# A change to a kernel

A Trainium2 kernel in raw Bass. Each change is traced through the code before it is run; then its result is given, and at the end why.

## The inputs

From the reference program:

~~~python
kernel_name = 'mk_flamingo_gated_d1_seqx_r4_4e4fe0'
~~~

The reference program's inputs, by name, type and shape:

~~~text
x: float32 [2, 1024, 256]
ctx_768: float32 [2, 64, 192]
g_xattn: float32 [1]
g_ffn: float32 [1]
L0_xattn_g_x: float32 [256]
L0_xattn_b_x: float32 [256]
L0_xattn_g_c: float32 [192]
L0_xattn_b_c: float32 [192]
L0_xattn_Wq: float32 [256, 1024]
L0_xattn_Wk: float32 [192, 1024]
L0_xattn_Wv: float32 [192, 1024]
L0_xattn_Wo: float32 [1024, 256]
L0_ffn_router_w: float32 [256, 8]
L0_ffn_router_b: float32 [8]
L0_ffn_w1: float32 [8, 256, 512]
L0_ffn_b1: float32 [8, 512]
L0_ffn_w2: float32 [8, 512, 256]
L0_ffn_b2: float32 [8, 256]
L0_ffn_sw1: float32 [2, 256, 512]
L0_ffn_sb1: float32 [2, 512]
L0_ffn_sw2: float32 [2, 512, 256]
L0_ffn_sb2: float32 [2, 256]
~~~

## The kernel

This version passes the check below. Parts that the changes do not touch are left out, as marked.

~~~python
import numpy as np
import concourse.bass as bass
from concourse import mybir
from contextlib import ExitStack
F32 = mybir.dt.float32
F32R = mybir.dt.float32r
I32 = mybir.dt.int32
U32 = mybir.dt.uint32
ALU = mybir.AluOpType
ACT = mybir.ActivationFunctionType
AX = mybir.AxisListType
P = 128
BATCH, SEQ, D = 2, 1024, 256
TOK = BATCH * SEQ
NT = TOK // P
TPB = SEQ // P
KD = D // P
H, DH, CTX, CDIM = 16, 64, 64, 192
NPAIR = H // 2
HJ = H * CTX
KC, CK = 2, CDIM // 2
E, S, HID = 8, 2, 512
HC = HID // P
SHC = S * HC
TOPK = 2
SLOT_TILES = TOK * TOPK // P + E - 1
SLOTS = SLOT_TILES * P
SUB = 256
TPS = SUB // P
NSUB = TOK // SUB
EARLY = 6
PAIRS = SHC // 2
BANK = 512
INNER = H * DH
EPS = 1e-5
SCALE = 1.0 / np.sqrt(DH)
BIAS_ROWS = E + S
GROUPS = ((0, 4), (4, 8), (8, NT))
LEAD = 4
ROW = D + 1
GROUP_OUT = 4
COPIES = 3
GAP = 32
def build(nc, x, ctx, g_xattn, g_ffn, g_x, b_x, g_c, b_c, Wq, Wk, Wv, Wo,
          router_w, router_b, w1, b1, w2, b2, sw1, sb1, sw2, sb2, out):
    st = ExitStack()
    with st:
        def sb(name, shape, dt=F32):
            return st.enter_context(nc.sbuf_tensor(name, shape, dt))
        def sem(name):
            return st.enter_context(nc.semaphore(name))
        psum = st.enter_context(nc.psum_tensor("psum", [P, 8 * BANK], F32))
        bank = [psum[:, i * BANK:(i + 1) * BANK] for i in range(8)]
        x_slot = nc.dram_tensor("x_slot", [SLOTS, ROW], F32, kind="Internal").ap()
        y_tok = nc.dram_tensor("y_tok", [TOPK * TOK + SLOTS, D], F32, kind="Internal").ap()
        HT_WORDS, W_WORDS, SW_WORDS = SHC * SUB, E * HC * D, S * KD * HID
        AT_X = 0
        AT_COLS = AT_X + NT * D
        AT_Y = AT_COLS + 2 * KD * SUB
        AT_YT = AT_Y + NT * ROW
        AT_W = AT_YT + KD * TOK
        AT_SW = AT_W + 2 * W_WORDS
        AT_STEP = AT_SW + 4 * SW_WORDS
        AT_W2 = AT_STEP + 2 * SUB * 2 + 2 * HT_WORDS
        END = AT_W2 + W_WORDS
        AT_W2_HI = AT_YT + EARLY * KD * SUB - W_WORDS
        assert AT_W2_HI >= AT_COLS
        ALIGN = 32
        origin = -(-nc.sbuf_base // ALIGN) * ALIGN
        sb("mapped", [P, END])
        def at_words(name, shape, word, dt=F32):
            return nc.alloc_sbuf_tensor_at(name, shape, dt, offset=origin + 4 * word)
        def split(name, shape, hi_word, lo_word):
            return (at_words(name + "_hi", shape, hi_word, F32R), at_words(name + "_lo", shape, lo_word, F32R))
        xs_all = at_words("xs_all", [P, NT, D], AT_X)
        y_all = at_words("y_all", [P, NT, ROW], AT_Y)
        yT = at_words("yT", [P, NT, KD, P], AT_YT)
        A_WORDS = BATCH * KD * HJ
        A = split("A", [P, BATCH, KD, HJ], AT_W, AT_W + A_WORDS)
        VW = split("VW", [P, BATCH, NPAIR, D], AT_W + 2 * A_WORDS, AT_W + 3 * A_WORDS)
        w1_raw = at_words("w1_raw", [P, E, KD, HID], AT_W)
        w1_s = split("w1", [P, E, KD, HID], AT_W + W_WORDS, AT_W)
        w2_raw = at_words("w2_raw", [P, E, HC, D], AT_W2)
        w2_s = split("w2", [P, E, HC, D], AT_W2_HI, AT_W2)
        sw_raw = at_words("sw_raw", [P, 2 * SW_WORDS], AT_SW + 2 * SW_WORDS)
        sw_s = split("sw", [P, 2 * SW_WORDS], AT_SW, AT_SW + 2 * SW_WORDS)
# ... lines 87 to 92 left out
        def row_of(word, specs):
            got = []
            for name, shape, dt in specs:
                got.append(at_words(name, shape, word, dt))
                word += int(np.prod(shape[1:]))
                word = -(-word // 8) * 8
            return got, word
        (ctx_sb, cn, cnT, kbd, wqT), end = row_of(AT_W + 2 * A_WORDS, [
            ("ctx_sb", [P, CDIM], F32), ("cn", [P, CDIM], F32), ("cnT", [P, KC, P], F32),
            ("kbd", [P, NPAIR, BATCH, P], F32), ("wqT", [P, NPAIR, KD, P], F32)])
        assert end <= AT_W + 4 * A_WORDS
        (Eb0, Eb1, half_sum, zbuf, xn_raw, xn_hi, xn_lo, pt_hi, pt_lo, ybuf, yTb, vbd), scratch = row_of(AT_STEP, [
            ("Eb0", [P, H, CTX], F32), ("Eb1", [P, H, CTX], F32), ("half_sum", [P, H, CTX // 2], F32),
# ... lines 106 to 109 left out
        NVEC, NCVEC = SHC + 2 * KD + E * HC, 2 * KC
        PADT, PADE = NT // 2, E // 2
        (zero_row, vec_rows, cvec_rows, b2_rows, st1, ones, before, iota_e_i, iota_tile_i, iota_slot_i, iota_e, iota_tile, iota_slot,
         oh, chosen, run_t0, run_t1, run_e0, run_e1, full_tile, tiles_e, start_e, tot, place, picked, pos_f, passed,
         emap_f, dif, ex, den, mv1, ve1, ra, rq, rb, r1, mx, sm, rinv, lg, v8, i8), end = row_of(scratch, [
             ("zero_row", [P, ROW], F32), ("vec_rows", [NVEC, P], F32), ("cvec_rows", [NCVEC, CK], F32), ("b2_rows", [COPIES * GAP, D], F32),
             ("st1", [P, NT, 6], F32), ("ones", [P, P], F32),
             ("before", [P, P], F32),
             ("iota_e_i", [P, E], I32), ("iota_tile_i", [P, NT], I32), ("iota_slot_i", [P, SLOT_TILES], I32),
             ("iota_e", [P, E], F32), ("iota_tile", [P, NT], F32), ("iota_slot", [P, SLOT_TILES], F32),
             ("oh", [P, TOPK, NT, E], F32), ("chosen", [P, NT, E], F32),
             ("run_t0", [P, PADT + NT, E], F32), ("run_t1", [P, PADT + NT, E], F32),
             ("run_e0", [P, PADE + E], F32), ("run_e1", [P, PADE + E], F32),
             ("full_tile", [P, E, NT], F32), ("tiles_e", [P, E], F32), ("start_e", [P, E], F32),
             ("tot", [P, NT, E], F32), ("place", [P, NT, E], F32), ("picked", [P, TOPK, NT, E], F32),
             ("pos_f", [P, TOPK, NT], F32), ("passed", [P, SLOT_TILES, E - 1], F32), ("emap_f", [P, SLOT_TILES], F32),
             ("dif", [P, NT], F32), ("ex", [P, NT], F32), ("den", [P, NT], F32),
             ("mv1", [P, NT, 2], F32), ("ve1", [P, NT], F32), ("ra", [P, NT], F32), ("rq", [P, NT], F32),
             ("rb", [P, NT], F32), ("r1", [P, NT], F32), ("mx", [P, 2, H], F32), ("sm", [P, 2, H], F32),
             ("rinv", [P, 2, H], F32), ("lg", [P, 2, E], F32), ("v8", [P, 2, 8], F32), ("i8", [P, 2, 8], U32)])
        assert AT_W2 <= scratch and end <= END, (scratch, end, END)
        run_t, run_e = (run_t0, run_t1), (run_e0, run_e1)
        ohp = picked
        def shared_buffers(name, cols_at, stage_at):
            return (split(name + "_cols", [P, TPS, KD, P], cols_at, cols_at + KD * SUB),
                    at_words(name + "_stage", [P, 2, 2, SUB], stage_at),
                    split(name + "_hT", [P, SHC, SUB], stage_at + 4 * SUB, stage_at + 4 * SUB + HT_WORDS))
        early = shared_buffers("early", AT_COLS, AT_STEP)
        late = shared_buffers("late", AT_W + W_WORDS, AT_W + W_WORDS + 2 * KD * SUB)
        y_got = at_words("y_got", [P, TOPK, NT, D], AT_W)
        assert TOPK * NT * D <= W_WORDS and 2 * KD * SUB + 4 * SUB + 2 * HT_WORDS <= W_WORDS
        (xsl, xsT_hi, xsT_lo, hs, hr, hr_hi, hr_lo, ysl), end = row_of(AT_STEP, [
            ("xsl", [P, 2, ROW], F32), ("xsT_hi", [P, KD, P], F32R), ("xsT_lo", [P, KD, P], F32R),
            ("hs", [P, HID], F32), ("hr", [P, HC, P], F32), ("hr_hi", [P, 2, HC, P], F32R),
            ("hr_lo", [P, 2, HC, P], F32R), ("ysl", [P, 2, D], F32)])
        assert end <= AT_W2 and 2 * ROW <= 4 * SUB
        ident = sb("ident", [P, P])
        vec_col, cvec_col = sb("vec_col", [P, NVEC]), sb("cvec_col", [CK, NCVEC])
        sb1_col = vec_col[:, 0:SHC]
        gx_col, bx_col = (vec_col[:, SHC + i * KD:SHC + (i + 1) * KD] for i in range(2))
        gc_col, bc_col = (cvec_col[:, i * KC:(i + 1) * KC] for i in range(2))
        b1_col = vec_col[:, NVEC - E * HC:]
        b1_cur = sb("b1_cur", [P, 2, HC])
        rw_sb = sb("rw_sb", [P, KD, E])
        rb_bc = sb("rb_bc", [P, E])
        bias_rows = sb("bias_rows", [COPIES * GAP, D], F32R)
        gate = sb("gate", [P, 2])
        tg = sb("tg", [P, 2])
        half_tg = sb("half_tg", [P, 1])
        minus_half = sb("minus_half", [P, NT])
        eps_col, warm = sb("eps_col", [P, 1]), sb("warm", [P, 1])
        stc, mvc, vec, rc = sb("stc", [P, 6]), sb("mvc", [P, 2]), sb("vec", [P, 1]), sb("rc", [P, 1])
        st2, mv2, ve2, r2 = sb("st2", [P, 2, 6]), sb("mv2", [P, 2, 2]), sb("ve2", [P, 2]), sb("r2", [P, 2])
        val = sb("val", [P, NT, TOPK])
        idx = sb("idx", [P, NT, TOPK])
        pos = sb("pos", [P, TOPK, NT], I32)
        emap = sb("emap", [P, SLOT_TILES], I32)
        dest = sb("dest", [P, SLOT_TILES], I32)
        spare = sb("spare", [P, SLOT_TILES], I32)
        prob = sb("prob", [P, TOPK, NT])
        wgt = sb("wgt", [P, TOPK, NT])
        comb = sb("comb", [P, NT, BIAS_ROWS])
        comb_cur = sb("comb_cur", [P, 2, TPS, COPIES * GAP])
        bias_w = sb("bias_w", [COPIES * GAP, 2, SUB], F32R)
        ld_ctx, ld_cvec, ld_k, ld_v, ld_o, ld_small, ld_gate, ld_b2 = (
            sem(n) for n in ("ld_ctx", "ld_cvec", "ld_k", "ld_v", "ld_o", "ld_small", "ld_gate", "ld_b2"))
        NX, NQ = 4, 2
        ld_q = [sem(f"ld_q{i}") for i in range(NQ)]
        ld_x = [sem(f"ld_x{i}") for i in range(NX)]
        ld_sw, ld_w1, ld_w2 = (sem(n) for n in ("ld_sw", "ld_w1", "ld_w2"))
# ... lines 180 to 202 left out
        route, chosen_ready, count_psum, dif_ready, ex_ready, pos_ready, routed_all = (
            sem(n) for n in ("route", "chosen_ready", "count_psum", "dif_ready", "ex_ready", "pos_ready", "routed_all"))
        cols_hi, cols_ready, comb_ready, ct_psum, bias_hi, cur_ready, sh_psum, sh_raw, sh_hi, sh_lo, acc_psum, acc_free = (
            sem(n) for n in ("cols_hi", "cols_ready", "comb_ready", "ct_psum", "bias_hi", "cur_ready", "sh_psum", "sh_raw",
                             "sh_hi", "sh_lo", "acc_psum", "acc_free"))
        second_choice, scattered = sem("second_choice"), sem("scattered")
        xsl_loaded = [sem(f"xsl_loaded{i}") for i in range(2)]
        xt_psum, xt_hi, xt_lo, b1_ready, h_psum, h_ready, ht_psum, ht_raw, ht_hi, ht_lo, ye_psum, ye_ready = (
            sem(n) for n in ("xt_psum", "xt_hi", "xt_lo", "b1_ready", "h_psum", "h_ready", "ht_psum", "ht_raw", "ht_hi",
                             "ht_lo", "ye_psum", "ye_ready"))
# ... lines 213 to 222 left out
        def at(t):
            return bass.ds(t, 1)
        def peeled(t):
            return isinstance(t, int)
        STEPS = range(-LEAD, NT + 3)
        LOOP0, LOOP1 = LEAD, NT - LEAD
        TOGETHER = 4
        WQ_BANK, K_BANKS, VEC_BANK = 1, (5, 6), 7
        FOLD_BANK, FOLDS = 1, 8
        FOLD_HALVES = (range(0, FOLDS // 2), range(FOLDS // 2, FOLDS))
        V_BANKS = (6, 7)
        VW_BANKS = (4, 5, 0, 1, 4, 6, 7, 1)
        VW_FIRST = 2
        VW_ORDER = ((0, 0), (0, 2), (1, 0), (1, 2), (0, 4), (0, 6), (1, 4), (1, 6))
        def attention(eng, step, before={}):
            for i in range(STEPS.start, LOOP0):
                if i in before:
                    before[i]()
                step(i, i % 2, lambda t: 0 <= t < NT, i)
            with eng.Fori(0, (LOOP1 - LOOP0) // TOGETHER) as j:
                for u in range(TOGETHER):
                    step(LOOP0 + u + j * TOGETHER, u % 2, lambda t: True, None)
            for i in range(LOOP1, STEPS.stop):
                if i in before:
                    before[i]()
                step(i, i % 2, lambda t: 0 <= t < NT, i)
        SW_PIECES = LOOP1 - LOOP0
        SW_PIECE = 2 * SW_WORDS // SW_PIECES
        SPLIT = 2
        W1_PER = 3
        W1_REST = E - W1_PER * (EARLY - 2 - SPLIT)
        W2_EARLY = (5, 6)
        W2_SPLIT = (*W2_EARLY, 7, 1, 2, 3, 4, 0)
        W2_POOL, W2_DVE = (5, 6, 1, 3), (7, 2, 4, 0)
        W2_BESIDE = {1: 4, 2: 0}
        LATER = (0, 1)
        DELAY = 3
        HALVES = (range(0, PAIRS // 2), range(PAIRS // 2, PAIRS))
        def turn_of(c):
            return c - len(LATER)
        ROUTED0 = 5
        ROUTED1 = SLOT_TILES - 2
        UNROLL = 8
        IN_FLIGHT = 4
        assert (ROUTED1 - ROUTED0) % UNROLL == 0
        assert UNROLL % IN_FLIGHT == 0
        def experts(eng):
            regs = [eng.alloc_register(f"expert{n}") for n in range(IN_FLIGHT)]
            def fetch(s, u):
                eng.load(regs[u % IN_FLIGHT], emap[0:1, at(s)])
            return (lambda u: eng.snap(regs[u % IN_FLIGHT], min_val=0, max_val=E - 1)), fetch
        def routed(eng, step, before={}):
            for s in range(ROUTED0):
                if s in before:
                    before[s]()
                step(s, s % 2, s)
            with eng.Fori(0, (ROUTED1 - ROUTED0) // UNROLL) as j:
                for u in range(UNROLL):
                    step(j * UNROLL + (u + ROUTED0), (u + ROUTED0) % 2, u + ROUTED0)
            for s in range(ROUTED1, SLOT_TILES):
                step(s, s % 2, s)
        PAIRS_OUT = NT // TPS
        POOL_PAIRS = (0, 2, 4)
        VECTOR_PAIRS = [pair for pair in range(PAIRS_OUT) if pair not in POOL_PAIRS]
        LAST = NSUB - 1
        def routed_pair(eng, pair):
            first = pair * TPS
            eng.wait_ge(y_loaded[first // GROUP_OUT], 16 * TOPK)
            eng.wait_ge(acc_free, min(first + TPS, LAST * TPS) + 2)
            return slice(first, first + TPS)
        def store(eng, pair, i, n):
            eng.wait_ge(out_ready[i], (n + 1) * TPS)
            tiles = slice(pair * TPS, (pair + 1) * TPS)
            eng.dma_start(out_rows[:, tiles, :], xs_all[:, tiles, :]).then_inc(out_stored, 16)
        def tiles_before(s, par):
            return (s // 2) * 16 if peeled(s) else (s - par) * 8
        @block.sync
        def _(sp):
            sp.dma_start(ctx_sb[:, :], ctx.rearrange("b j c -> (b j) c")).then_inc(ld_ctx, 16)
            for i in range(NQ):
                piece = slice(i * INNER // NQ, (i + 1) * INNER // NQ)
                sp.dma_start(wq_sb[:, :, piece], Wq[:, piece].rearrange("(k p) n -> p k n", p=P)).then_inc(ld_q[i], 16)
            sp.dma_start(wk_sb[0:CK], Wk.rearrange("(k p) n -> p k n", p=CK)).then_inc(ld_k, 16)
            n = NT // NX
            sp.dma_start(xs_all[:, 0:n, :], x_rows[:, 0:n, :]).then_inc(ld_x[0], 16)
            sp.dma_start(wv_sb[0:CK], Wv.rearrange("(k p) n -> p k n", p=CK)).then_inc(ld_v, 16)
            for i in range(1, NX):
                sp.dma_start(xs_all[:, i * n:(i + 1) * n, :], x_rows[:, i * n:(i + 1) * n, :]).then_inc(ld_x[i], 16)
            sp.dma_start(wo_sb[:, :, :], Wo.rearrange("(c p) n -> p c n", p=P)).then_inc(ld_o, 16)
            sp.dma_start(sw_raw[:, 0:SW_WORDS].rearrange("p (s k n) -> p s k n", s=S, k=KD),
                         sw1.rearrange("s (k p) n -> p s k n", p=P)).then_inc(ld_sw, 16)
            sp.dma_start(sw_raw[:, SW_WORDS:].rearrange("p (m n) -> p m n", m=SHC),
                         sw2.rearrange("s (m p) n -> p (s m) n", p=P)).then_inc(ld_sw, 16)
            sp.dma_start(gate[:, 0:1], g_xattn.partition_broadcast(P)).then_inc(ld_gate, 16)
            sp.dma_start(gate[:, 1:2], g_ffn.partition_broadcast(P)).then_inc(ld_gate, 16)
            sp.dma_start(rw_sb[:, :, :], router_w.rearrange("(k p) e -> p k e", p=P)).then_inc(ld_b2, 16)
            sp.dma_start(rb_bc[:, :], router_b.partition_broadcast(P)).then_inc(ld_b2, 16)
            sp.wait_ge(rows_zeroed, 1)
            for n in range(COPIES):
                sp.dma_start(b2_rows[n * GAP:n * GAP + E, :], b2).then_inc(ld_b2, 16)
                sp.dma_start(b2_rows[n * GAP + E:n * GAP + BIAS_ROWS, :], sb2).then_inc(ld_b2, 16)
            sp.wait_ge(zeros_ready, 2)
            sp.dma_start(x_slot_tiles.rearrange("s p d -> p s d"),
                         zero_row[:, :].unsqueeze(1).broadcast_to([P, SLOT_TILES, ROW])).then_inc(zero_filled, 16)
            sp.wait_ge(o_psum, NT)
            sp.dma_start(w1_raw[:, :, :, :], w1.rearrange("e (k p) n -> p e k n", p=P)).then_inc(ld_w1, 16)
            sp.wait_ge(routed_all, 1)
            sp.wait_ge(pos_ready, 1)
            sp.wait_ge(zero_filled, 16)
            sp.dma_start(w2_raw[:, :, :, :], w2.rearrange("e (m p) n -> p e m n", p=P)).then_inc(ld_w2, 16)
            sp.wait_ge(scattered, 16 * TOPK * NT)
            sp.wait_ge(sh_lo, EARLY * PAIRS)
            for s in range(2):
                sp.dma_start(xsl[:, s, :], x_slot_tiles[s]).then_inc(xsl_loaded[s], 16)
            def load(s, par):
                sp.wait_ge(xt_lo, s - 1)
                sp.dma_start(xsl[:, par, :], x_slot_tiles[at(s)].rearrange("a p d -> p (a d)")
                             ).then_inc(xsl_loaded[par], 16)
            with sp.Fori(0, (SLOT_TILES - 3) // 2) as j:
                for u in range(2):
                    load(j * 2 + (u + 2), u)
            load(SLOT_TILES - 1, (SLOT_TILES - 1) % 2)
            sp.wait_ge(ye_psum, SLOT_TILES)
            sp.wait_ge(y_stored[0], 16 * ((SLOT_TILES + 1) // 2))
            sp.wait_ge(y_stored[1], 16 * (SLOT_TILES // 2))
            for g in range(NT // GROUP_OUT):
                tiles = slice(g * GROUP_OUT, (g + 1) * GROUP_OUT)
                for k in range(TOPK):
                    sp.dma_start(y_got[:, k, tiles, :], y_tok_tiles[:, k, tiles, :]).then_inc(y_loaded[g], 16)
            for n, pair in enumerate(VECTOR_PAIRS):
                store(sp, pair, 1, n)
            sp.wait_ge(out_stored, 16 * NT // TPS)
        @block.gpsimd
        def _(pool):
            nc.gpsimd.memset(minus_half[:, :], -0.5).then_inc(consts_a, 1)
            nc.gpsimd.memset(eps_col[:, :], EPS).then_inc(consts_a, 1)
            nc.gpsimd.memset(ones[:, :], 1.0).then_inc(consts_a, 1)
            pool.wait_ge(consts_a, 3)
            nc.gpsimd.affine_select(out=ident[:, :], in_=ones[:, :], compare_op=ALU.is_equal, fill=0.0, base=0,
                                    pattern=[[-1, P]], channel_multiplier=1).then_inc(consts, 1)
            nc.gpsimd.affine_select(out=before[:, :], in_=ones[:, :], compare_op=ALU.is_gt, fill=0.0, base=0,
                                    pattern=[[1, P]], channel_multiplier=-1).then_inc(consts, 1)
            nc.gpsimd.memset(kbd[:, :, :, :], 0.0).then_inc(kv_zeroed, 1)
            pool.wait_ge(cmv_ready, 1)
            nc.gpsimd.tensor_scalar(vec[:, :], mvc[:, 1:2], EPS, None, ALU.add).then_inc(cve_ready, 1)
            pool.wait_ge(cve_ready, 1)
            nc.gpsimd.tensor_tensor(rc[:, :], vec[:, :], minus_half[:, 0:1], ALU.pow).then_inc(crc_ready, 1)
            nc.gpsimd.memset(vbd[:, :, :, :], 0.0).then_inc(kv_zeroed, 1)
# ... lines 371 to 378 left out
            def twice(group):
                first, end = GROUPS[group]
                g, n = slice(first, end), group * 6
                pool.wait_ge(mv1_ready, end)
                nc.gpsimd.tensor_scalar(ve1[:, g], mv1[:, g, 1], EPS, None, ALU.add).then_inc(r1_step, 1)
                pool.wait_ge(r1_step, n + 1)
# ... lines 385 to 395 left out
            def beside_last():
                pool.wait_ge(kv_psum, 4)
                name_rows(0)
                columns_rest(0)
            twice(0)
            def name_rows(choice):
                return nc.gpsimd.iota(y_all[:, :, D:].bitcast(I32), [[P, NT], [1, 1]], base=choice * TOK,
                                      channel_multiplier=1).then_inc(second_choice, 1)
# ... lines 404 to 436 left out
            def columns_rest(c):
                pool.wait_ge(cols_hi, c + 1)
                nc.gpsimd.tensor_tensor(cols_l[:, :, :, :], yT[:, c * TPS:(c + 1) * TPS, :, :],
                                        cols_h[:, :, :, :].bitcast(F32), ALU.subtract).then_inc(cols_ready, 1)
            attention(pool, step, {-1: lambda: twice(1), NT - 2: beside_last})
            for c in LATER:
                for j in range(PAIRS):
                    pool.wait_ge(sh_hi, c * PAIRS + j + 1)
                    pair = slice(2 * j, 2 * j + 2)
                    nc.gpsimd.tensor_tensor(hT_l[:, pair, :], stage[:, j % 2, :, :], hT_h[:, pair, :].bitcast(F32),
                                            ALU.subtract).then_inc(sh_lo, 1)
                columns_rest(c + 1)
            pool.wait_ge(pos_ready, 1)
# ... lines 450 to 479 left out
        def _(act):
# ... lines 481 to 496 left out
            def blocks(dst, n, src, scale):
                act.wait_ge(kv_psum, n + 1)
                g = n % 2
                src = src[:, :].rearrange("p (c b j) -> p c b j", c=NPAIR // 2, b=BATCH)
                for a in range(2):
                    rows = slice(a * DH, (a + 1) * DH)
                    nc.scalar.activation(dst[rows, g * 4:(g + 1) * 4, :, a * CTX:(a + 1) * CTX], src[rows],
                                         ACT.Copy, scale=float(scale)).then_inc(kv_ready, 1)
# ... lines 505 to 510 left out
            def fold_out(half):
                for n in FOLD_HALVES[half]:
                    act.wait_ge(fold_psum, n + 1)
                    k, c = n // 4, (n % 4) * 2
                    nc.scalar.activation(A[0][:, :, k, c * P:(c + 2) * P].rearrange("p b (c n) -> p c b n", c=2),
                                         bank[FOLD_BANK + n % 4].rearrange("p (c b n) -> p c b n", c=2, b=BATCH), ACT.Copy
                                         ).then_inc(fold_hi, 1)
            def values_blocks():
                for n in range(2):
                    blocks(vbd, 2 + n, bank[V_BANKS[n]], 1.0)
            def values_out():
                for n, (b, c) in enumerate(VW_ORDER):
                    act.wait_ge(vw_psum, n + 1)
                    nc.scalar.activation(VW[0][:, b, c:c + 2, :],
                                         bank[VW_BANKS[n]].rearrange("p (c n) -> p c n", c=2),
                                         ACT.Copy).then_inc(vw_hi, 1)
                act.wait_ge(ld_gate, 32)
                nc.scalar.activation(tg[:, :], gate[:, :], ACT.Tanh).then_inc(tg_ready, 1)
# ... lines 529 to 575 left out
            def columns(c, buffers):
                nc.scalar.activation(buffers[0][0][:, :, :, :], yT[:, bass.ds(c * TPS, TPS), :, :], ACT.Copy
                                     ).then_inc(cols_hi, 1)
            def shared(c, buffers, pairs=range(PAIRS)):
                _, stage, (hT_h, _) = buffers
                for j in pairs:
                    act.wait_ge(sh_psum, c * PAIRS + (j + 1))
                    if not (peeled(c) and c * PAIRS + j < 2):
                        act.wait_ge(sh_lo, c * PAIRS + (j - 1))
                    for u in range(2):
                        last = nc.scalar.activation(stage[:, j % 2, u, :], bank[2 + j][:, u * SUB:(u + 1) * SUB], ACT.Gelu,
                                                    bias=sb1_col[:, 2 * j + u:2 * j + u + 1])
                    last.then_inc(sh_raw, 1)
                    act.wait_ge(sh_raw, c * PAIRS + (j + 1))
                    nc.scalar.activation(hT_h[:, 2 * j:2 * j + 2, :], stage[:, j % 2, :, :], ACT.Copy).then_inc(sh_hi, 1)
            def warm_gelu():
                nc.scalar.activation(warm[:, :], minus_half[:, 0:1], ACT.Gelu)
            def first_columns():
                act.wait_ge(yt_ready, TPS)
                columns(0, early)
            attention(act, step, {-3: lambda: fold_out(0), -2: lambda: fold_out(1), -1: values_blocks,
                                  NT - 2: first_columns,
                                  NT - 1: warm_gelu, NT: lambda: shared(0, early, range(1, 2)),
                                  NT + 1: lambda: shared(0, early, range(2, PAIRS))})
            act.wait_ge(yt_ready, NT)
            columns(1, early)
# ... lines 602 to 606 left out
            def w1_round(experts):
                for e in experts:
                    nc.scalar.activation(w1_s[0][:, at(e), :, :], w1_raw[:, at(e), :, :], ACT.Copy
                                         ).then_inc(w1_hi_ready, 1)
            def w2_round(e):
                nc.scalar.activation(w2_s[0][:, e, :, :], w2_raw[:, e, :, :], ACT.Copy).then_inc(w2_hi_ready, 1)
            act.wait_ge(ld_w1, 16)
            with act.Fori(SPLIT, EARLY - 2) as c:
                shared(c, early)
                columns(c + 1, early)
                w1_round((c - SPLIT) * W1_PER + n for n in range(W1_PER))
            shared(EARLY - 2, early)
            columns(EARLY - 1, early)
            w1_round(range(E - W1_REST, E))
            act.wait_ge(ld_w2, 16)
            act.wait_ge(cols_ready, EARLY - 1)
            for e in W2_EARLY:
                w2_round(e)
            shared(EARLY - 1, early)
            act.wait_ge(cols_ready, EARLY)
            act.wait_ge(scattered, 16 * TOPK * NT)
            for e in (7, 1, 2):
                w2_round(e)
            def turned(s, par):
                act.wait_ge(xt_psum, s + 1)
                nc.scalar.activation(xsT_hi[:, :, :], bank[par][:, 0:D].rearrange("p (k n) -> p k n", k=KD), ACT.Copy
                                     ).then_inc(xt_hi, 1)
            def output(s, par):
                act.wait_ge(ye_psum, s + 1)
                if not peeled(s) or s >= 2:
                    act.wait_ge(y_stored[par], tiles_before(s, par))
                nc.scalar.activation(ysl[:, par, :], bank[6 + par][:, 0:D], ACT.Copy).then_inc(ye_ready, 1)
            def step(s, par, *_):
                if not peeled(s) or s + 1 < SLOT_TILES:
                    turned(s + 1, 1 - par)
                else:
                    act.wait_ge(h_psum, SLOT_TILES)
                    columns(EARLY, late)
                if not peeled(s) or s >= 2:
                    output(s - 2, par)
                act.wait_ge(ht_psum, s + 1)
                act.wait_ge(b1_ready, s + 1)
                if not peeled(s) or s >= 1:
                    act.wait_ge(ht_lo, s)
                for m in range(HC):
                    last = nc.scalar.activation(hr[:, m, :], bank[4 + par][:, m * P:(m + 1) * P], ACT.Gelu,
                                                bias=b1_cur[:, par, m:m + 1])
                last.then_inc(ht_raw, 1)
                act.wait_ge(ht_raw, s + 1)
                nc.scalar.activation(hr_hi[:, par, :, :], hr[:, :, :], ACT.Copy).then_inc(ht_hi, 1)
            turned(0, 0)
            for e in (3, 4, 0):
                w2_round(e)
            routed(act, step)
            for s in (SLOT_TILES - 2, SLOT_TILES - 1):
                output(s, s % 2)
            shared(EARLY, late)
            for c in range(EARLY + 1, NSUB):
                columns(c, late)
                shared(c, late)
            for n, pair in enumerate(POOL_PAIRS):
                store(act, pair, 0, n)
        @block.tensor
        def _(pe):
            pe.wait_ge(consts, 2)
            def context():
                pe.wait_ge(ld_cvec, 32)
                nc.tensor.transpose(bank[0][0:CK, 2 * P:2 * P + NCVEC], cvec_rows[:, :], ident[0:NCVEC, 0:NCVEC]
                                    ).then_inc(cvec_psum, 1)
                pe.wait_ge(cn_ready, 1)
                for k in range(KC):
                    last = nc.tensor.transpose(bank[0][0:CK, k * P:(k + 1) * P], cn[:, k * CK:(k + 1) * CK], ident[:, :])
                last.then_inc(cnt_psum, 1)
            def heads(w, g, out):
                for u in range(4):
                    c = g * 4 + u
                    for k in range(KC):
                        last = nc.tensor.matmul(out[:, u * P:(u + 1) * P], w[0:CK, k, c * P:(c + 1) * P],
                                                cnT[0:CK, k, :], start=(k == 0), stop=(k == KC - 1))
                last.then_inc(kv_psum, 1)
            for n in range(4):
                if n % (4 // NQ) == 0:
                    pe.wait_ge(ld_q[n // (4 // NQ)], 16)
                if n == 2:
                    context()
# ... lines 692 to 737 left out
            def step(i, par, has, fixed):
                q = 1 - par
                if has(i):
                    for c in range(NPAIR):
                        if c == 0 and fixed == 0:
                            pe.wait_ge(vw_lo, 7)
                        if c % 4 == 0:
                            pe.wait_ge(p_ready, i * 2 + (c // 4 + 1))
                        if c == NPAIR // 2 and (fixed is None or i >= 2):
                            pe.wait_ge(yt_ready, i - 1)
                        last = nc.tensor.transpose(bank[6 + c // 4][:, (c % 4) * P:(c % 4 + 1) * P],
# ... lines 749 to 775 left out
                if has(i - 2):
                    pe.wait_ge(yt_ready, i - 1)
                    if has(i + 3):
                        pe.wait_ge(xn_raw_ready, i + 4)
                    if fixed is not None and i >= 3:
                        pe.wait_ge(l_ready, i - 2)
                    for k in range(KD):
# ... lines 783 to 785 left out
                def output(parts, start, stop):
                    b = i // TPB
                    n = 0
                    for p_part, v_part in parts:
                        for c in range(NPAIR):
                            last = nc.tensor.matmul(bank[1][:, 0:D], p_part[:, c, :],
                                                    v_part[:, at(b), c, :].rearrange("p b n -> p (b n)"),
                                                    start=start and n == 0, stop=stop and n == NPAIR - 1)
                            n += 1
                    return last
# ... lines 796 to 805 left out
                if has(i - 1):
# ... lines 807 to 809 left out
                    last.then_inc(yt_psum, 1)
                if has(i) and has(i + 2):
                    output(((pt_lo, VW[0]),), False, True).then_inc(o_psum, 1)
            def hidden(c, buffers, pairs=range(PAIRS)):
                (cols_h, cols_l), _, _ = buffers
                pe.wait_ge(cols_ready, c + 1)
                for j in pairs:
                    if not peeled(c) or c >= 1:
                        pe.wait_ge(sh_raw, (c - 1) * PAIRS + (j + 1))
                    for u in range(2):
                        s, hc = (2 * j + u) // HC, (2 * j + u) % HC
                        n = 0
                        for w_part, x_part in ((sw1_s[0], cols_h), (sw1_s[1], cols_h), (sw1_s[0], cols_l)):
                            for k in range(KD):
                                last = nc.tensor.matmul(bank[2 + j][:, u * SUB:(u + 1) * SUB],
                                                        w_part[:, s, k, hc * P:(hc + 1) * P], x_part[:, :, k, :],
                                                        start=(n == 0), stop=(n == 3 * KD - 1))
                                n += 1
                    last.then_inc(sh_psum, 1)
            def bias_columns(c, steps=1):
                pe.wait_ge(comb_ready, turn_of(c) + 1)
                for n in range(steps):
                    for t in range(TPS):
                        last = nc.tensor.transpose(bank[0][0:COPIES * GAP, n * SUB + t * P:n * SUB + (t + 1) * P],
                                                   comb_cur[:, n, t, :], ident[:, :])
                last.then_inc(ct_psum, 1)
            def later_biases(c):
                pe.wait_ge(cur_ready, turn_of(c) + 1)
                for t in range(TPS):
                    last = nc.tensor.matmul(bank[1][:, t * D:(t + 1) * D], bias_w[:, 1, t * P:(t + 1) * P],
                                            bias_rows[:, :], start=True, stop=True)
                last.then_inc(bias_psum, 1)
            def project(c, buffers, with_bias=True, with_later=False, middle=None):
                _, _, (hT_h, hT_l) = buffers
                def products(j, h_part, w_parts, start=False, stop=False):
                    for t in range(TPS):
                        for m in (2 * j, 2 * j + 1):
                            for w_part in w_parts:
                                last = nc.tensor.matmul(bank[6 + t][:, 0:D], h_part[:, m, t * P:(t + 1) * P], w_part[:, m, :],
                                                        start=start and m == 2 * j and w_part is w_parts[0],
                                                        stop=stop and m == 2 * j + 1)
                        if stop:
                            last.then_inc(acc_psum, 1)
                pe.wait_ge(acc_free, c * TPS + TPS)
                for j in range(PAIRS):
                    pe.wait_ge(sh_hi, c * PAIRS + (j + 1))
                    products(j, hT_h, sw2_s, start=(j == 0))
                    if j == 1 and with_bias:
                        pe.wait_ge(cur_ready, turn_of(c) + 1)
                        for t in range(TPS):
                            nc.tensor.matmul(bank[6 + t][:, 0:D], bias_w[:, 0, t * P:(t + 1) * P], bias_rows[:, :],
                                             start=False, stop=False)
                        if with_later:
                            later_biases(c)
                    if j == PAIRS - 1 and middle:
                        middle()
                    if j >= 1:
                        pe.wait_ge(sh_lo, c * PAIRS + j)
                        products(j - 1, hT_l, sw2_s[0:1])
                pe.wait_ge(sh_lo, c * PAIRS + PAIRS)
                products(PAIRS - 1, hT_l, sw2_s[0:1], stop=True)
            def hidden_first(half):
                pe.wait_ge(sw_ready, SW_PIECES)
                hidden(0, early, HALVES[half])
            attention(pe, step, {-3: lambda: fold(0), -2: lambda: fold(1), -1: values, NT - 1: lambda: hidden_first(0), NT: lambda: hidden_first(1)})
            project(0, early, with_bias=False)
            pe.wait_ge(chosen_ready, 1)
            chosen_flat = chosen[:, :, :].rearrange("p t e -> p (t e)")
            nc.tensor.matmul(bank[0][:, 0:P], before[:, :], chosen_flat, start=True, stop=True)
            nc.tensor.matmul(bank[1][:, 0:P], ones[:, :], chosen_flat, start=True, stop=True).then_inc(count_psum, 1)
            hidden(1, early)
            project(1, early, with_bias=False)
            def shared_step(c, buffers, with_later=False, middle=None):
                hidden(c, buffers, HALVES[0])
                bias_columns(c, 2 if with_later else 1)
                hidden(c, buffers, HALVES[1])
                project(c, buffers, with_later=with_later, middle=middle)
            pe.wait_ge(b2_ready, 1)
            shared_step(SPLIT, early)
            with pe.Fori(DELAY, DELAY + len(LATER)) as c:
                shared_step(c, early, with_later=True)
            def turn(s, par):
                pe.wait_ge(xsl_loaded[par], tiles_before(s, par) + 16)
                if not peeled(s) or s >= 2:
                    pe.wait_ge(xt_lo, s - 1)
                for k in range(KD):
                    last = nc.tensor.transpose(bank[par][:, k * P:(k + 1) * P], xsl[:, par, k * P:(k + 1) * P], ident[:, :])
                last.then_inc(xt_psum, 1)
            def give(s, par, u):
                pe.wait_ge(ht_lo, s + 1)
                if not peeled(s) or s >= 2:
                    pe.wait_ge(ye_ready, s - 1)
                n, e = 0, expert(u)
                for h_part, w_part in ((hr_hi, w2_s[0]), (hr_hi, w2_s[1]), (hr_lo, w2_s[0])):
                    for m in range(HC):
                        last = nc.tensor.matmul(bank[6 + par][:, 0:D], h_part[:, par, m, :],
                                                w_part[:, at(e), m, :].rearrange("p e n -> p (e n)"),
                                                start=(n == 0), stop=(n == 3 * HC - 1))
                        n += 1
                last.then_inc(ye_psum, 1)
            def step(s, par, u):
# ... lines 911 to 924 left out
                if not peeled(s) or s >= 2:
                    if peeled(s) and s == 2:
                        pe.wait_ge(w2_dve, len(W2_DVE))
                        pe.wait_ge(w2_pool, len(W2_POOL))
                        pe.wait_ge(acc_free, EARLY * TPS + 2)
                    give(s - 2, par, u - 2)
                pe.wait_ge(h_ready, s + 1)
# ... lines 932 to 935 left out
                last.then_inc(ht_psum, 1)
            shared_step(EARLY - 1, early, middle=lambda: turn(0, 0))
            pe.wait_ge(w1_ready, E)
            pe.wait_ge(sh_raw, EARLY * PAIRS)
            expert, fetch = experts(pe)
            fetch(0, 0)
            routed(pe, step)
            give(SLOT_TILES - 2, SLOT_TILES % 2, SLOT_TILES - 2)
            hidden(EARLY, late, range(0, 1))
            give(SLOT_TILES - 1, (SLOT_TILES - 1) % 2, SLOT_TILES - 1)
            hidden(EARLY, late, range(1, PAIRS))
            bias_columns(EARLY)
            pe.wait_ge(ye_ready, SLOT_TILES)
            project(EARLY, late)
            for c in range(EARLY + 1, NSUB):
                shared_step(c, late)
        @block.vector
        def _(dve):
# ... lines 954 to 960 left out
            nc.vector.tensor_scalar(cn[:, :], ctx_sb[:, :], mvc[:, 0:1], rc[:, 0:1], ALU.subtract, ALU.mult
                                    ).then_inc(cn_ready, 1)
            def statistics(first, end):
                for t in range(first, end):
                    if t % (NT // NX) == 0:
                        dve.wait_ge(ld_x[t // (NT // NX)], 16)
                    nc.vector.bn_stats(st1[:, t, :], xs_all[:, t, :]).then_inc(st1_ready, 1)
            def moments(first, end):
                for t in range(first, end):
                    dve.wait_ge(st1_ready, t + 1)
                    nc.vector.bn_aggr(mv1[:, t, :], st1[:, t, :]).then_inc(mv1_ready, 1)
# ... lines 972 to 978 left out
            def fold_rest(half):
                for n in FOLD_HALVES[half]:
                    dve.wait_ge(fold_psum, n + 1)
                    dve.wait_ge(fold_hi, n + 1)
                    k, c = n // 4, (n % 4) * 2
                    part = [a[:, :, k, c * P:(c + 2) * P].rearrange("p b (c n) -> p c b n", c=2) for a in A]
                    nc.vector.tensor_tensor(part[1], bank[FOLD_BANK + n % 4].rearrange("p (c b n) -> p c b n", c=2, b=BATCH),
                                            part[0].bitcast(F32), ALU.subtract).then_inc(fold_lo, 1)
            def fold_and_statistics():
                fold_rest(1)
                statistics(*GROUPS[1])
                moments(*GROUPS[1])
            def more_statistics():
                statistics(*GROUPS[2])
                moments(*GROUPS[2])
            def values_rest(pieces):
                for n in pieces:
                    b, c = VW_ORDER[n]
                    dve.wait_ge(vw_psum, n + 1)
                    dve.wait_ge(vw_hi, n + 1)
                    nc.vector.tensor_tensor(VW[1][:, b, c:c + 2, :], bank[VW_BANKS[n]].rearrange("p (c n) -> p c n", c=2),
                                            VW[0][:, b, c:c + 2, :].bitcast(F32), ALU.subtract).then_inc(vw_lo, 1)
            def small_things():
                dve.wait_ge(ld_b2, (2 + 2 * COPIES) * 16)
                nc.vector.tensor_copy(bias_rows[:, :], b2_rows[:, :]).then_inc(b2_hi, 1)
                dve.wait_ge(b2_hi, 1)
                r = slice(2 * GAP, 3 * GAP)
                nc.vector.tensor_tensor(bias_rows[r, :], b2_rows[r, :], bias_rows[r, :].bitcast(F32), ALU.subtract
                                        ).then_inc(b2_ready, 1)
                nc.vector.tensor_scalar(half_tg[:, :], tg[:, 1:2], 1.0 / S, None, ALU.mult).then_inc(htg_ready, 1)
                dve.wait_ge(counters, 5)
                nc.vector.tensor_copy(iota_e[:, :], iota_e_i[:, :]).then_inc(htg_ready, 1)
                nc.vector.tensor_copy(iota_tile[:, :], iota_tile_i[:, :]).then_inc(htg_ready, 1)
                nc.vector.tensor_copy(iota_slot[:, :], iota_slot_i[:, :]).then_inc(htg_ready, 1)
            def alone():
                dve.wait_ge(consts, 2)
# ... lines 1015 to 1087 left out
            def columns_rest(c, buffers):
                cols_h, cols_l = buffers[0]
                dve.wait_ge(cols_hi, c + 1)
                nc.vector.tensor_tensor(cols_l[:, :, :, :], yT[:, bass.ds(c * TPS, TPS), :, :],
                                        cols_h[:, :, :, :].bitcast(F32), ALU.subtract).then_inc(cols_ready, 1)
            def hidden_rest(c, j, buffers):
                _, stage, (hT_h, hT_l) = buffers
                dve.wait_ge(sh_hi, c * PAIRS + (j + 1))
                pair = slice(2 * j, 2 * j + 2)
                nc.vector.tensor_tensor(hT_l[:, pair, :], stage[:, j % 2, :, :], hT_h[:, pair, :].bitcast(F32),
                                        ALU.subtract).then_inc(sh_lo, 1)
            def bias_weights(c, with_later=False):
                for n, b in enumerate((c, c - DELAY) if with_later else (c,)):
                    last = nc.vector.tensor_copy(
                        comb_cur[:, n, :, :].rearrange("p t (n e) -> p t n e", n=COPIES)[:, :, :, 0:BIAS_ROWS],
                        comb[:, bass.ds(b * TPS, TPS), :].unsqueeze(2).broadcast_to([P, TPS, COPIES, BIAS_ROWS]))
                last.then_inc(comb_ready, 1)
            def bias_split(c, steps=1):
                dve.wait_ge(ct_psum, turn_of(c) + 1)
                src = bank[0][:, 0:steps * SUB].rearrange("p (n t) -> p n t", n=steps)
                nc.vector.tensor_copy(bias_w[:, 0:steps, :], src[0:COPIES * GAP]).then_inc(bias_hi, 1)
                dve.wait_ge(bias_hi, turn_of(c) + 1)
                part = bias_w[GAP:2 * GAP, 0:steps, :]
                nc.vector.tensor_tensor(part, src[GAP:2 * GAP], part.bitcast(F32), ALU.subtract).then_inc(cur_ready, 1)
            def add_shared(c, t, done):
                dve.wait_ge(acc_psum, c * TPS + (t + 1))
                row = xs_all[:, at(c * TPS + t), :].rearrange("p a d -> p (a d)")
                nc.vector.scalar_tensor_tensor(row, bank[6 + t][:, 0:D], half_tg[:, 0:1], row, ALU.mult, ALU.add
                                               ).then_inc(done, 1)
            def add_later(c):
                dve.wait_ge(bias_psum, c - DELAY + 1)
                for t in range(TPS):
                    row = xs_all[:, at((c - DELAY) * TPS + t), :].rearrange("p a d -> p (a d)")
                    nc.vector.scalar_tensor_tensor(row, bank[1][:, t * D:(t + 1) * D], half_tg[:, 0:1], row, ALU.mult,
                                                   ALU.add)
            count = [0]
            def link(ins):
                count[0] += 1
                ins.then_inc(route, 1)
                dve.wait_ge(route, count[0])
# ... lines 1128 to 1184 left out
            for t in range(TPS):
                add_shared(1, t, acc_free)
            def w2_rest(e):
                dve.wait_ge(w2_hi_ready, W2_SPLIT.index(e) + 1)
                nc.vector.tensor_tensor(w2_s[1][:, e, :, :], w2_raw[:, e, :, :], w2_s[0][:, e, :, :].bitcast(F32),
                                        ALU.subtract).then_inc(w2_dve, 1)
            def hidden_rests(c, buffers, before={}, with_later=False):
                for j in range(PAIRS):
                    if j in before:
                        before[j]()
                    hidden_rest(c, j, buffers)
                    if j == 1:
                        bias_split(c, 2 if with_later else 1)
                if with_later:
                    add_later(c)
            def w1_rests(experts, before):
                for n, e in enumerate(experts):
                    dve.wait_ge(w1_hi_ready, before + (n + 1))
                    nc.vector.tensor_tensor(w1_s[1][:, at(e), :, :], w1_raw[:, at(e), :, :],
                                            w1_s[0][:, at(e), :, :].bitcast(F32), ALU.subtract).then_inc(w1_ready, 1)
            def add_step(c):
                for t in range(TPS):
                    add_shared(c, t, acc_free)
            bias_weights(SPLIT)
            hidden_rests(SPLIT, early)
            columns_rest(SPLIT + 1, early)
            with dve.Fori(DELAY, DELAY + len(LATER)) as c:
                bias_weights(c, with_later=True)
                first = (c - DELAY) * W1_PER
                w1_rests([first + n for n in range(W1_PER)], first)
                add_step(c - 1)
                hidden_rests(c, early, with_later=True)
                columns_rest(c + 1, early)
            bias_weights(EARLY - 1)
            w1_rests(range(E - W1_REST, E), E - W1_REST)
            add_step(EARLY - 2)
            hidden_rests(EARLY - 1, early)
            bias_weights(EARLY)
            w2_rest(7)
            def turned(s, par):
                dve.wait_ge(xt_hi, s + 1)
                nc.vector.tensor_tensor(dest[:, at(s)], xsl[:, par, D:].bitcast(I32), spare[:, at(s)], ALU.min)
                nc.vector.tensor_tensor(xsT_lo[:, :, :], bank[par][:, 0:D].rearrange("p (k n) -> p k n", k=KD),
                                        xsT_hi[:, :, :].bitcast(F32), ALU.subtract).then_inc(xt_lo, 1)
            def hidden_left(s, par):
                dve.wait_ge(ht_hi, s + 1)
                nc.vector.tensor_tensor(hr_lo[:, par, :, :], hr[:, :, :], hr_hi[:, par, :, :].bitcast(F32), ALU.subtract
                                        ).then_inc(ht_lo, 1)
            def step(s, par, u):
                if not peeled(s) or s >= 2:
                    dve.wait_ge(ht_raw, s - 1)
                nc.vector.tensor_copy(b1_cur[:, par, :], b1_col[:, bass.ds(expert(u) * HC, HC)]).then_inc(b1_ready, 1)
                dve.wait_ge(h_psum, s + 1)
                nc.vector.tensor_copy(hs[:, :], bank[2 + par][:, :]).then_inc(h_ready, 1)
                if not peeled(s) or s + 1 < SLOT_TILES:
                    fetch(s + 1, u + 1)
                    turned(s + 1, 1 - par)
                if not peeled(s) or s >= 1:
                    hidden_left(s - 1, 1 - par)
                if peeled(s) and s + 1 == SLOT_TILES:
                    columns_rest(EARLY, late)
            expert, fetch = experts(dve)
            fetch(0, 0)
            turned(0, 0)
            add_step(EARLY - 1)
            w2_rest(2)
            routed(dve, step, {s: lambda e=e: w2_rest(e) for s, e in W2_BESIDE.items()})
            hidden_left(SLOT_TILES - 1, (SLOT_TILES - 1) % 2)
            def add_routed(pair, done):
                tiles = routed_pair(dve, pair)
                for k in range(TOPK):
                    if k:
                        dve.wait_ge(first_added[1], (VECTOR_PAIRS.index(pair) + 1) * TPS)
                    for t in range(tiles.start, tiles.stop):
                        row = xs_all[:, t, :]
                        nc.vector.scalar_tensor_tensor(row, y_got[:, k, t, :], wgt[:, k, t:t + 1], row, ALU.mult, ALU.add
                                                       ).then_inc(done if k else first_added[1], 1)
            for c in range(EARLY, LAST):
                hidden_rests(c, late)
                bias_weights(c + 1)
                columns_rest(c + 1, late)
                if c == LAST - 1:
                    add_routed(VECTOR_PAIRS[0], out_ready[1])
                add_step(c)
            add_routed(VECTOR_PAIRS[1], out_ready[1])
            hidden_rests(LAST, late, {2: lambda: add_routed(VECTOR_PAIRS[2], out_ready[1])})
            for pair in VECTOR_PAIRS[3:-1]:
                add_routed(pair, out_ready[1])
            add_routed(VECTOR_PAIRS[-1], both_added)
            dve.wait_ge(both_added, TPS)
            for t in range(TPS):
                add_shared(LAST, t, out_ready[1])
_INS = ['x', 'ctx_768', 'g_xattn', 'g_ffn', 'L0_xattn_g_x', 'L0_xattn_b_x', 'L0_xattn_g_c', 'L0_xattn_b_c', 'L0_xattn_Wq',
        'L0_xattn_Wk', 'L0_xattn_Wv', 'L0_xattn_Wo', 'L0_ffn_router_w', 'L0_ffn_router_b', 'L0_ffn_w1', 'L0_ffn_b1',
        'L0_ffn_w2', 'L0_ffn_b2', 'L0_ffn_sw1', 'L0_ffn_sb1', 'L0_ffn_sw2', 'L0_ffn_sb2']
def kernel(**inputs):
    import numpy as _np
    import concourse.bacc as _bacc
    from concourse import mybir as _mybir
    from concourse.bass_utils import run_bass_kernel_spmd as _run
    nc = _bacc.Bacc("TRN2", target_bir_lowering=False, num_devices=1)
    arrays, args = {}, []
    for name in _INS:
        a = _np.ascontiguousarray(inputs[name])
        arrays[f"in_{name}"] = a
        args.append(nc.dram_tensor(f"in_{name}", a.shape, _mybir.dt.from_np(a.dtype), kind="ExternalInput").ap())
    out = nc.dram_tensor("out_0", (BATCH, SEQ, D), F32, kind="ExternalOutput").ap()
# ... lines 1292 to 1295 left out
~~~

## The check

Each version is built for the chip and then run in the instruction-level simulator with its race detector on. The run must end, and the outputs must be finite and agree with the reference within bounds. A version can fail by a data race, a semaphore race, a deadlock, NaN or inf, wrong values, a read of memory that it has not written, or a refusal by the build. The simulator fills memory that was never written with NaN and refuses most reads of bytes that still belong to an earlier tile.

## Change 1, to the kernel above

~~~diff
--- before.py
+++ after.py
@@ -142,7 +142,7 @@
             ("xsl", [P, 2, ROW], F32), ("xsT_hi", [P, KD, P], F32R), ("xsT_lo", [P, KD, P], F32R),
             ("hs", [P, HID], F32), ("hr", [P, HC, P], F32), ("hr_hi", [P, 2, HC, P], F32R),
             ("hr_lo", [P, 2, HC, P], F32R), ("ysl", [P, 2, D], F32)])
-        assert end <= AT_W2 and 2 * ROW <= 4 * SUB
+        assert end <= AT_W2 and ROW <= 2 * SUB
         ident = sb("ident", [P, P])
         vec_col, cvec_col = sb("vec_col", [P, NVEC]), sb("cvec_col", [CK, NCVEC])
         sb1_col = vec_col[:, 0:SHC]
@@ -331,8 +331,8 @@
             sp.wait_ge(zero_filled, 16)
             sp.dma_start(w2_raw[:, :, :, :], w2.rearrange("e (m p) n -> p e m n", p=P)).then_inc(ld_w2, 16)
             sp.wait_ge(scattered, 16 * TOPK * NT)
-            sp.wait_ge(sh_lo, EARLY * PAIRS)
             for s in range(2):
+                sp.wait_ge(sh_lo, EARLY * PAIRS - 1 + s)
                 sp.dma_start(xsl[:, s, :], x_slot_tiles[s]).then_inc(xsl_loaded[s], 16)
             def load(s, par):
                 sp.wait_ge(xt_lo, s - 1)
@@ -852,6 +852,8 @@
                             last.then_inc(acc_psum, 1)
                 pe.wait_ge(acc_free, c * TPS + TPS)
                 for j in range(PAIRS):
+                    if j == PAIRS - 1 and middle:
+                        middle()
                     pe.wait_ge(sh_hi, c * PAIRS + (j + 1))
                     products(j, hT_h, sw2_s, start=(j == 0))
                     if j == 1 and with_bias:
@@ -861,8 +863,6 @@
                                              start=False, stop=False)
                         if with_later:
                             later_biases(c)
-                    if j == PAIRS - 1 and middle:
-                        middle()
                     if j >= 1:
                         pe.wait_ge(sh_lo, c * PAIRS + j)
                         products(j - 1, hT_l, sw2_s[0:1])
@@ -1220,7 +1220,8 @@
             add_step(EARLY - 2)
             hidden_rests(EARLY - 1, early)
             bias_weights(EARLY)
-            w2_rest(7)
+            for e in (7, 2):
+                w2_rest(e)
             def turned(s, par):
                 dve.wait_ge(xt_hi, s + 1)
                 nc.vector.tensor_tensor(dest[:, at(s)], xsl[:, par, D:].bitcast(I32), spare[:, at(s)], ALU.min)
@@ -1247,7 +1248,6 @@
             fetch(0, 0)
             turned(0, 0)
             add_step(EARLY - 1)
-            w2_rest(2)
             routed(dve, step, {s: lambda e=e: w2_rest(e) for s, e in W2_BESIDE.items()})
             hidden_left(SLOT_TILES - 1, (SLOT_TILES - 1) % 2)
             def add_routed(pair, done):
~~~

### Trace

1. Hunks in order.
 - The assert becomes `ROW <= 2 * SUB` (257 <= 512).
 - SP waits `sh_lo` at `EARLY * PAIRS - 1 + s` before each of the first two `xsl` loads.
 - In `project`, `middle()` moves ahead of the `sh_hi` wait and products of j = 3. It touches bank 0, `xsl_loaded` and `xt_psum`.
 - DVE's `w2_rest(2)` moves up beside `w2_rest(7)` and leaves its place after `add_step(EARLY - 1)`. It touches `w2_s[1]`, `w2_hi_ready` and `w2_dve`.

2. Layout from AT_STEP, in words. Early `stage` holds 1024 words: slot 0 is 0..511, slot 1 is 512..1023, and early `hT_h` starts at 1024. `xsl` slot 0 is 0..256 and slot 1 is 257..513. `row_of` rounds 514 up to 520, so `xsT_hi` is 520..775, `xsT_lo` is 776..1031, and `hs` starts at 1032.

3. Do the two loads land on live stage bytes? PAIRS = 4, so the waits are 23 and 24. In chunk 5, `hidden_rest(5, 2)` reads stage slot 0 and raises `sh_lo` to 23. `hidden_rest(5, 3)` reads slot 1 and raises it to 24. Load 0 covers 0..256, all in slot 0, and is covered by 23. Load 1 reaches words 512 and 513 in slot 1, and its wait is 24. Both loads are ordered.

4. Can the earlier `middle()` hang? `turn(0, 0)` needs `xsl_loaded[0] >= 16`, so it needs `scattered` and `sh_lo >= 23`. All `hidden(5)` matmuls precede `project(5)`. ACT at j = 2 waits `sh_psum` 23 and `sh_lo` 21; DVE then waits `sh_hi` 23. Neither needs a PE increment from j = 3. The PE work that now follows the turn also contained no increment before the old position, so whatever waits the left-out Pool lines hold, they lose nothing. No cycle.

5. Bank 0 at the turn: its last reader is `bias_split(5)`. PE waited `cur_ready` at j == 1, which follows both DVE reads. The transposes therefore write a free bank. Banks 6 and 7, with their open accumulation, are untouched.

6. `w2_rest(2)`: `W2_SPLIT.index(2)` is 4, so it waits `w2_hi_ready >= 5`. ACT issues experts 5, 6, 7, 1, 2 before its `turned(0, 0)`, with waits only on `cols_ready` 6 and `scattered` in between, plus those inside `shared(5)`. DVE has already done `hidden_rests(5)` by then. The operands and the in-place lo write are unchanged. It closes.

7. What does an earlier `xt_psum` release? ACT's `turned(0, 0)` waits `xt_psum >= 1` and writes `xsT_hi`, words 520..775. These lie in stage slot 1, whose last reader is DVE's `hidden_rest(5, 3)`: `stage[:, j % 2, :, :]` with j = 3. Formerly the chain ran `sh_lo` 24, SP load, `xsl_loaded[0]`, PE, `xt_psum`, ACT. Now its first link is only 23.

8. Does another printed line carry 24 to ACT before that write? In `shared(5)` at j = 3, ACT waits `sh_lo >= 22`. `cols_ready` 6 comes from DVE's `columns_rest(5)`, earlier than `hidden_rests(5)`. PE's last `sh_lo` wait before the moved turn is at j = 2, value 22; its waits for 23 and 24 follow. `scattered` counts Pool's scatters, whose issue lines are left out; SP formerly kept a separate `sh_lo` wait beside it. `w2_round(7)`, `(1)` and `(2)` contain no wait. The printed code leaves the pair unordered: ACT writing 520..775 and DVE reading 512..1023. The three w2 copies make an actual overlap unlikely, but elapsed time is no ordering.

9. Remaining neighbours. `xsT_lo` is written by DVE itself, after `hidden_rest(5, 3)` in its FIFO, but its words 776..1023 lie in stage slot 1, which `hidden_rest(5, 3)` reads, and program order is no wait: this write too relied on the chain that carried 24. Its words 1024..1031 overlap `hT_h` m = 0, which PE read in j = 0, before the turn; the Trainium skill (PSUM page, engine versus sequencer instructions) says matmuls complete in program order, so `xt_psum` covers those reads. `hs` is written after `h_psum`, behind all of `project(5)`. `ysl` and `hr` come later still. PE's `xsl` slot 0 read is after its load.

10. Weighing: counts, values and progress hold. The weak spot is the `xsT_hi` write over stage slot 1, with DVE's `xsT_lo` write behind it, formerly protected through the first load's wait for 24. A race detector that follows semaphore order should report it, although ordinary timing would give correct numbers. The remaining doubt is an ordering hidden in the left-out Pool lines, or a detector that credits late increments. The forecast is a data race between ACT and DVE in SBUF.

Verdict before the run: it fails with a data race (chance of passing: 32 in 100).

### Result

The version failed with a data race.

~~~text
RaceCondition: Single-core race (core 0)
WRITE(xsT_hi_141) without proper synchronization with prior op READ(early_stage_131) which is DVE instruction #365, but this WRITE is only synchronized with DVE instructions through #364.
Prior Instruction I-6224 : DVE TensorTensor wait:S[sh_hi]>=24 out=[dt.float32r@early_hT_lo_133_set+1536:[[2048, 128], [1, 512]]] in=[dt.float32@early_stage_131_set+512:[[1024, 128], [1, 512]], dt.float32@early_hT_hi_132_set+1536:[[2048, 128], [1, 512]]] op=AluOpType.subtract  update:S[sh_lo]++1
Current Instruction I-1519 : ACT Activation wait:S[xt_psum]>=1 out=[dt.float32r@xsT_hi_141_set:[[256, 128], [1, 256]]] in=[dt.float32@psum_set:[[4096, 128], [1, 256]], 0, 1, 0] func=ActivationFunctionType.Copy  update:S[xt_hi]++1
~~~

## Trying a fix

Steps 7 and 8 found this fault: ACT's `xsT_hi` write waits only for `xt_psum>=1`, while DVE #365, waiting `sh_hi>=24`, reads stage slot 1 (+512). ACT must see `sh_lo` 24 before `turned(0, 0)`; a wait there keeps the early load and turn.

~~~diff
--- before.py
+++ after.py
@@ -655,4 +655,5 @@
                 act.wait_ge(ht_raw, s + 1)
                 nc.scalar.activation(hr_hi[:, par, :, :], hr[:, :, :], ACT.Copy).then_inc(ht_hi, 1)
+            act.wait_ge(sh_lo, EARLY * PAIRS)
             turned(0, 0)
             for e in (3, 4, 0):
~~~

The 24th `sh_lo` increment completes DVE's last early stage read, so ACT writes `xsT_hi` after it. ACT raised `sh_hi` to 24 earlier in `shared(EARLY - 1, early)`, so the wait closes no cycle. DVE's `xsT_lo` write follows through `xt_hi`. Later `sh_lo` increments come from DVE after the counted ones. The remaining risk is another neighbour of the earlier turn or of `w2_rest(2)` in left-out lines. Chance of passing: 90 in 100.

The patched version passed the check.

The run confirms that the race is gone in the simulator; the patched version was not run on a chip. The patch cures the fault, since ACT now waits for DVE's last read of early stage. It keeps the early first load, turn and `w2_rest(2)`, giving up only ACT's unsafe early write. Holding SP's first load until 24 would also order the write, but would take back that hunk; it was not run. No run tested the change's hunks separately.

## Why change 1 failed

The rule: a buffer may be written over another's bytes only after the last read of them. It comes from the code's shared `AT_STEP` base. Before change 1, SP's `sh_lo` wait of 24 protected `xsT_hi`, passed on through the load, PE and `xt_psum`.

A chip has the same hazard: the Trainium skill's overview calls unsynchronized access to the same memory a real hazard.

The trace in hindsight. Steps 7 and 8 decided it, and they hold: the chain's first link fell from 24 to 23, and the other printed waits carry less.

Step 8 left the Pool scatter lines open. The result settles that doubt: no hidden order brought the DVE read to ACT. The pass of the patched version, in the simulator, agrees with steps 3, 4 and 6, which found the loads ordered, no cycle and the moved `w2_rest(2)` sound.

To carry over. When a wait is lowered, moved or removed, check every later access on any engine that relied on it through a chain of semaphores, not only the bytes that the guarded instruction itself writes. Here the chain was load, PE, `xt_psum`, ACT, and the access was the write of `xsT_hi` over stage slot 1.
